# A change to a kernel

A Trainium2 kernel in raw Bass. Each change is traced through the code before it is run; then its result is given, and at the end why.

## The inputs

The reference program's inputs, by name, type and shape:

~~~text
L0_attn_x: float32 [8, 1024, 256]
L0_attn_Wq: float32 [256, 256]
L0_attn_Wk: float32 [256, 256]
L0_attn_Wv: float32 [256, 256]
L0_attn_Wo: float32 [256, 256]
L0_attn_Wa: float32 [256, 16]
L0_attn_ba: float32 [16]
L0_attn_Wb: float32 [256, 16]
L0_attn_bb: float32 [16]
L0_attn_Wgd: float32 [256, 128]
L0_attn_Wgu: float32 [128, 256]
L0_attn_rms_w: float32 [16, 16]
L0_attn_qcw: float32 [256, 4]
L0_attn_qcb: float32 [256]
L0_attn_kcw: float32 [256, 4]
L0_attn_kcb: float32 [256]
L0_attn_vcw: float32 [256, 4]
L0_attn_vcb: float32 [256]
L0_ffn_gate_w: float32 [256, 8]
L0_ffn_w1: float32 [8, 256, 512]
L0_ffn_b1: float32 [8, 512]
L0_ffn_ln1_g: float32 [8, 512]
L0_ffn_ln1_b: float32 [8, 512]
L0_ffn_w2: float32 [8, 512, 256]
L0_ffn_b2: float32 [8, 256]
L0_ffn_ln_g: float32 [256]
L0_ffn_ln_b: float32 [256]
~~~

## The kernel

This version passes the check below. Parts that the changes do not touch are left out, as marked.

~~~python
from contextlib import ExitStack
import concourse.bass as bass
from concourse import mybir
F32 = mybir.dt.float32
F16 = mybir.dt.float16
I32 = mybir.dt.int32
ALU = mybir.AluOpType
ACT = mybir.ActivationFunctionType
AX = mybir.AxisListType.X
P = 128
B, T, D = 8, 1024, 256
H, DH = 16, 16
E, HID = 8, 512
TB = 128
NB = T // TB
KC = D // P
MC = HID // P
TAPS = 4
HALO = TAPS - 1
GRP = 3 * KC
HB = B // 2
HT = HB * TB
NG = NB * B
NTOK = NG * P
ROWS = 512
TILES = 2 * NTOK // ROWS + E - 1
SLOTS = TILES * ROWS
XW = D + 1
BIG = 32768.0
RING = 4
FRING = 8
UNITS = 2 * GRP + 2 + 2 + 4
STORED = UNITS - 2
CH = 4
NCH = TB // CH
PAIRS = CH * (CH - 1) // 2
PAIRD = PAIRS + CH
QG = 2
NQ = NCH // QG
POOL_TAPS = 3
QRING = 4
STEPS = 12
Q_UNITS = {49: 1, 50: 2, 53: 3, 58: 4, 61: 5, 62: 6, 64: 7, 66: 8, 68: 9, 70: 10, 71: 11, 76: 12, 80: 13, 82: 14, 83: 15, 84: 16,
     114: 17, 119: 18, 121: 19, 123: 20, 125: 21, 126: 22, 128: 23, 130: 24, 132: 25, 137: 26, 140: 27, 142: 28, 144: 29,
     146: 30, 147: 31, 148: 32}
Q_SCATTER = 44
Q_HALVES = {0: 45, 1: 46, 2: 48, 14: 49, 15: 50, 16: 51, 17: 52, 18: 53, 19: 54, 20: 55, 21: 56, 22: 57, 23: 58, 24: 59, 25: 61, 26:
     62, 27: 64, 40: 65, 41: 66, 42: 67, 43: 68, 44: 69, 45: 71, 46: 72, 47: 73, 48: 74, 49: 75, 50: 76, 51: 77, 52: 78, 53:
     80, 65: 81, 66: 82, 67: 83, 68: 84, 69: 85, 70: 86, 71: 87, 72: 88, 73: 89, 74: 90, 75: 91, 76: 92, 77: 93}
Q_NORM = 113
Q_TILES = {0: 95, 1: 96, 18: 97, 19: 98, 21: 99, 23: 100, 25: 101, 27: 102, 29: 103, 31: 104, 32: 105, 34: 106, 36: 107, 38: 108,
     40: 109, 42: 110, 44: 111, 45: 112, 62: 113}
Q_LAST = {0: 115, 1: 116, 3: 117, 6: 118, 8: 119, 11: 120, 13: 121, 16: 122, 18: 123, 21: 124, 23: 125, 26: 126, 28: 127, 30: 128}
LN_EPS = 1e-5
RMS_EPS = 1e-6
NORM_MIN = 1e-12
MAGIC = float(0x5F3759DF)
def bass_delta_moe(nc, x, wqkv, cw, wab, wgd, wgu, wo, gate, w1, w2, b2, rows, cols, out):
    ctx = ExitStack()
    with ctx:
        def sb(name, shape, dt=F32):
            return ctx.enter_context(nc.sbuf_tensor(name, shape, dt))
        def ps(name, shape, dt=F32):
            return ctx.enter_context(nc.psum_tensor(name, shape, dt))
        def sem(name):
            return ctx.enter_context(nc.semaphore(name))
        def dram(name, shape, dt=F32):
            return nc.dram_tensor(name, shape, dt, kind="Internal").ap()
        qkv_dram = dram("qkv_scratch", (NB, 3, B, H * DH, TB))
        ab_dram = dram("ab_scratch", (NB, 2, B, H, TB))
        o_dram = dram("o_scratch", (NB, B, H * DH, TB))
        gate_dram = dram("gate_scratch", (NB, KC, P, B * TB))
        xn_dram = dram("xn_scratch", (NG, P, D))
        xh_dram = dram("xh_scratch", (NG, P, D))
        xs_dram = dram("xs_scratch", (SLOTS, XW))
        ys_dram = dram("ys_scratch", (SLOTS, D))
        z_dram = dram("z_scratch", (NG, P, D))
        ecol_dram = dram("ecol_scratch", (E, P, 2 * MC))
        b1_dram = dram("b1_scratch", (E, HID))
        brow_dram = dram("brow_scratch", (E, 2, HID + D), F16)
# ... lines 81 to 90 left out
        WPW = KC * TAPS * 3 * D
        wp_flat = sb("wp", [P, 2 * WPW], F16)
# ... lines 93 to 99 left out
        wo_sb = sb("wo_sb", [P, KC, D])
# ... lines 101 to 104 left out
        NCOL = cols.shape[1]
# ... lines 106 to 109 left out
        ECOL = 3 * MC
# ... lines 111 to 116 left out
        x_in = row_flat[:, 0:RING * D].rearrange("p (r d) -> p r d", r=RING)
        xn_row = row_flat[:, RING * D:2 * RING * D].rearrange("p (r d) -> p r d", r=RING)
        rowpair = row_flat[:, :].rearrange("p (r a w) -> p r a w", r=RING, a=2)
        xhl = sb("xhl", [P, RING, 2 * D], F16)
# ... lines 121 to 124 left out
        xT_flat = sb("xT", [P, 2 * 2 * KC * B * (HALO + TB)], F16)
# ... lines 126 to 130 left out
        o_out = sb("o_out", [P, DH, TB])
        prod_q = sb("prod_q", [P, QRING, QG * CH * DH * DH])
        q_flat = prod_q[:, :, :].rearrange("p h x -> p (h x)")
        og_parts = q_flat[:, 0:4 * HT].rearrange("p (n c) -> p n c", n=4)
        og = wp_flat[:, 2 * KC * B * TB:4 * KC * B * TB].bitcast(F32).rearrange("p (k c) -> p k c", k=KC)
        shifted = og_parts[:, 0, :].rearrange("p (g e) -> p g e", e=E)
        expd = og_parts[:, 1, :].rearrange("p (g e) -> p g e", e=E)
        tot = og_parts[:, 2, :].rearrange("p (e g) -> p e g", e=E)
# ... lines 139 to 163 left out
        CSQ = CH * DH * DH
# ... lines 165 to 178 left out
        HG = NG // 4
# ... lines 180 to 185 left out
        XTW = 2 * 2 * KC * ROWS
# ... lines 187 to 197 left out
        act_sb = passing[:, 2 * HID:2 * HID + 2 * MC * 2 * P].rearrange("p (a m t) -> p a m t", a=2, m=MC)
        y_sb = row_flat[:, 0:4 * D].rearrange("p (u c d) -> p u c d", u=2, c=2)
        fstat = sb("fstat", [P, RING, 6])
        s_sb = xT_flat[:, 0:4 * D].bitcast(F32).rearrange("p (a d) -> p a d", a=2)
        oT_v = wp_flat[:, 0:2 * KC * B * TB].bitcast(F32).rearrange("p (g b t) -> p g b t", g=KC, b=B)
        x_ps = ps("x_ps", [P, 2, HT], F16)
        h_ps = ps("h_ps", [P, 2, HT])
# ... lines 205 to 211 left out
        def unit_ps(i):
            return h_ps[:, i, :] if i < 2 else t_ps[:, 2 * (i - 2):2 * (i - 1), :].rearrange("p a b -> p (a b)")
        xtr_ps = x_ps[:, 0, :].rearrange("p (h k t) -> p h k t", h=2, k=KC)
        so_ps = (y_ps[:, 0, :], h_ps[:, 0, 0:D])
# ... lines 216 to 222 left out
        pair_in0 pair_in1 pair_in2 pair_in3 pair_w scat0 scat1 scat2 scat3
        xe_in0 xe_in1 w1_e0 w1_e1 w2_e0 w2_e1 x_tr x_ev wt_done h_full sq_done var_done r_done t_done t_tr g_done y_full y_ev y_out0 y_out1
        fx_in0 fx_in1 fx_in2 fx_in3 fx_in4 fx_in5 fx_in6 fx_in7 ga0 ga1 ga2 ga3 ga4 ga5 ga6 ga7 fsum fneg fctr fsum2 fvar frstd z_norm fmul z_ready z_silu
        z_out0 z_out1 z_out2 z_out3
        og_in oT_in og_done s_full s_free ax_in0 ax_in1 ax_in2 ax_in3 a_mul res_done out0 out1 out2 out3""".split()
        s = {n: sem(n) for n in names}
        def ring(name, n=RING):
            return [s[f"{name}{i}"] for i in range(n)]
        x_in_s, xn_out_s, xh_out_s, stage_out_s = ring("x_in"), ring("xn_out"), ring("xh_out"), ring("stage_out")
        pair_in_s, scat_s, fx_in_s, ga_s = ring("pair_in"), ring("scat"), ring("fx_in", FRING), ring("ga", FRING)
        z_out_s, ax_in_s, out_s = ring("z_out"), ring("ax_in"), ring("out")
        w1_raw_s, w1_out_s = ring("w1_raw", 4), ring("w1_out", 2)
        xe_in_s, w1_e_s, w2_e_s, y_out_s = ring("xe_in", 2), ring("w1_e", 2), ring("w2_e", 2), ring("y_out", 2)
        N_CONST = 10
        N_IN = 9
        N_STORE = NB * STORED
        def stage_index(tau, w):
            return tau * STORED + (w if w < 2 * GRP else w - 2)
# ... lines 241 to 251 left out
        wtap_v = qg[:, :, :, :].rearrange("p n i c -> p (n i c)")[:, 0:3 * D]
        def f_in(g):
            return (x_in, xn_row)[g % FRING // RING][:, g % RING, :]
        block = ctx.enter_context(nc.Block())
        def tile_of(dram_, n):
            tau, b = n // B, n % B
            return dram_[b, tau * TB:(tau + 1) * TB, :]
        @block.sync
        def _(sp):
            sp.dma_start(cols_sb[:, :], cols).then_inc(s["w_in"], 16)
            for n in range(RING):
                sp.dma_start(x_in[:, n, :], tile_of(x, n)).then_inc(x_in_s[n], 16)
            sp.dma_start(taps_b, cw.rearrange("(o k) c -> o k c", o=1).broadcast_to([P, TAPS, 3 * D])).then_inc(s["w_in"], 16)
            sp.dma_start(wqkv_raw, wqkv.rearrange("(k p) c -> p k c", p=P)).then_inc(s["w_in"], 16)
# ... lines 266 to 268 left out
            sp.dma_start(wgu_sb[:, :], wgu).then_inc(s["w_in"], 16)
            sp.dma_start(wo_sb[:, :, :], wo.rearrange("(k p) c -> p k c", p=P)).then_inc(s["w_in"], 16)
            sp.dma_start(rows_sb[:, :, :], rows.rearrange("(o r) d -> o r d", o=1).broadcast_to([P, 2, D])).then_inc(s["w_in"], 16)
            def w1_load(e):
                for k in range(KC):
                    r = (e % 2) * KC + k
                    sp.dma_start(w1_raw[:, r, :], w1[e, k * P:(k + 1) * P, :]).then_inc(w1_raw_s[r], 16)
            def w1_store(e):
                sp.wait_ge(s["w1_split"], e + 1)
                sp.dma_start(w1_dram[e], w1_parts[:, e % 2, :, :, :].rearrange("p h k c -> p (h k c)")).then_inc(w1_out_s[e % 2], 16)
                if e + 2 < E:
                    w1_load(e + 2)
# ... lines 281 to 287 left out
            def row_step(n):
                sl = n % RING
                sp.wait_ge(s["xn_ready"], n + 1)
                if n + RING < NG:
                    sp.dma_start(x_in[:, sl, :], tile_of(x, n + RING)).then_inc(x_in_s[sl], 16)
                sp.dma_start(xn_dram[n], xn_row[:, sl, :]).then_inc(xn_out_s[sl], 16)
                sp.wait_ge(s["xlo_ready"], n + 1)
                sp.dma_start(xh_dram[n], xhl[:, sl, :].bitcast(F32)).then_inc(xh_out_s[sl], 16)
            def unit_store(tau, w):
                if 2 * GRP <= w < 2 * GRP + 2:
# ... lines 298 to 315 left out
            def stage_total(slot, upto):
                n = 0
                for i in range(slot, upto, RING):
                    w = i % STORED
                    n += 32 if 2 * GRP <= w < 2 * GRP + 2 else 16
                return n
            def load_heads(tau):
                for sl in range(RING):
                    sp.wait_ge(stage_out_s[sl], stage_total(sl, tau * STORED + 2 * GRP + 2))
                if tau >= 1:
                    sp.wait_ge(s["heads_free"], tau)
                for src, dst in ((1, 0), (0, 1), (2, 2)):
                    sp.dma_start(kqv[:, dst, :, :].rearrange("p d t -> p (d t)"),
                                 qkv_dram[tau, src].rearrange("b (h d) t -> (b h) (d t)", h=H)).then_inc(s["heads_in"], 16)
                for which, dst in ((0, decay[:, :]), (1, beta[:, :])):
                    sp.dma_start(dst, ab_dram[tau, which].rearrange("b h t -> (b h) t")).then_inc(s["heads_in"], 16)
            def store_o(tau):
                sp.wait_ge(s["o_ready"], tau + 1)
                sp.dma_start(o_dram[tau].rearrange("b (h j) t -> (b h) (j t)", h=H),
                             o_out[:, :, :].rearrange("p j t -> p (j t)")).then_inc(s["o_out"], 16)
# ... lines 336 to 372 left out
            def pair_load(g):
                sl = g % RING
                if g >= RING:
                    sp.wait_ge(scat_s[sl], g // RING * 32)
                for a in range(2):
                    sp.dma_start(rowpair[:, sl, a, 0:D], xh_dram[g]).then_inc(pair_in_s[sl], 16)
# ... lines 379 to 392 left out
            def load_rows(k):
                sl = k % 2
                if k >= 2:
                    sp.wait_ge(s["x_tr"], 2 * (k - 1))
                    sp.wait_ge(s["wt_done"], k - 1)
                sp.dma_start(x_e[:, sl, :, :], xs_dram.rearrange("(k c p) w -> k p c w", c=MC, p=P)[k]).then_inc(xe_in_s[sl], 16)
# ... lines 399 to 414 left out
            def store_y(u):
                sp.wait_ge(s["y_ev"], 2 * u + 2)
                sp.dma_start(ys_view[u], y_sb[:, u % 2, :, :]).then_inc(y_out_s[u % 2], 16)
# ... lines 418 to 439 left out
            def xn_load(g):
                if g >= FRING:
                    sp.wait_ge(s["z_silu"], g - FRING + 1)
                sp.dma_start(f_in(g), xn_dram[g]).then_inc(fx_in_s[g % FRING], 16)
            for r in range(2):
                sp.wait_ge(y_out_s[r], TILES * 16)
            for g in range(FRING):
                xn_load(g)
            for g in range(NG):
                if g == 6:
                    store_o(5)
                if g == 16:
                    load_heads(7)
                if g == 56:
                    store_o(6)
                sp.wait_ge(s["z_silu"], g + 1)
                sp.dma_start(z_dram[g], xhl[:, g % RING, :].bitcast(F32)).then_inc(z_out_s[g % RING], 16)
                if g + FRING < NG:
                    xn_load(g + FRING)
            for sl in range(RING):
                sp.wait_ge(z_out_s[sl], NG // RING * 16)
            def res_load(g):
                sl = g % RING
                if g >= RING:
                    sp.wait_ge(s["res_done"], g - RING + 1)
                sp.dma_start(x_in[:, sl, :], tile_of(x, g)).then_inc(ax_in_s[sl], 16)
                sp.dma_start(xn_row[:, sl, :], z_dram[g]).then_inc(ax_in_s[sl], 16)
            for g in range(RING):
                res_load(g)
            for tau in range(NB):
                if tau > 0:
                    sp.wait_ge(s["s_full"], tau * B)
                sp.dma_start(og[:, :, :], gate_dram[tau].rearrange("g p t -> p g t")).then_inc(s["og_in"], 16)
                if tau == NB - 1:
                    store_o(tau)
                sp.wait_ge(s["o_out"], (tau + 1) * 16)
                if tau > 0:
                    sp.wait_ge(s["og_done"], tau * 2)
                for g in range(KC):
                    sp.dma_start(oT_v[:, g, :, :], o_dram[tau].rearrange("b (g c) t -> g c b t", g=KC)[g]).then_inc(s["oT_in"], 16)
                for b in range(B):
                    n = tau * B + b
                    sp.wait_ge(s["res_done"], n + 1)
                    sp.dma_start(tile_of(out, n), xhl[:, n % RING, :].bitcast(F32)).then_inc(out_s[n % RING], 16)
                    if n + RING < NG:
                        res_load(n + RING)
            for sl in range(RING):
                sp.wait_ge(out_s[sl], NG // RING * 16)
        @block.tensor
        def _(pe):
            def split3(out_, w_hi, w_lo, x_hi, x_lo, n, of):
                parts = ((w_hi, x_hi), (w_hi, x_lo), (w_lo, x_hi))
                for i, (a_, b_) in enumerate(parts):
                    last = nc.tensor.matmul(out_, a_, b_, start=(n == 0 and i == 0), stop=(n == of - 1 and i == 2))
                return last
# ... lines 495 to 498 left out
            def transposes(n):
                sl = n % RING
                pe.wait_ge(s["xlo_ready"], n + 1)
                if n >= 1:
                    pe.wait_ge(s["tr_free"], n)
                for h in range(2):
                    for k in range(KC):
                        last = nc.tensor.transpose(xtr_ps[:, h, k, :], xhl[:, sl, h * D + k * P:h * D + (k + 1) * P], ident16[:, :])
                last.then_inc(s["tr_full"], 1)
            def xpart(tau, h, k, half):
                return xT[:, tau % 2, h, k, half * HB:(half + 1) * HB, HALO:]
            def unit(tau, w):
# ... lines 511 to 532 left out
                else:
                    half, g = (w - 2 * GRP - 4) // 2, w % 2
                    pe.wait_ge(s["gd_ready"], tau * 2 + half + 1)
                    last = nc.tensor.matmul(o_, wgu_sb[:, g * P:(g + 1) * P], gd_sb[:, half, :], start=True, stop=True)
                last.then_inc(s["u_full"], 1)
            nq = [0]
            def queries(upto):
                while nq[0] < upto:
                    q = nq[0]
                    src = prod_q[:, q % QRING, :].rearrange("p (k i x) -> p k i x", k=QG, i=DH)
                    pe.wait_ge(s["pq_full"], QG * (q + 1))
                    if q > 0:
                        pe.wait_ge(s["q_free"], q)
                    for i in range(DH):
                        last = nc.tensor.matmul(q_ps[:, 0:QG * DH * CH].rearrange("p (k x) -> p k x", k=QG), ident[:, :], src[:, :, i, :], start=i == 0, stop=i == DH - 1)
                    last.then_inc(s["q_full"], 1)
                    nq[0] = q + 1
# ... lines 550 to 576 left out
            def rows_in(k, j):
                sl = k % 2
                pe.wait_ge(xe_in_s[sl], 16 * (k // 2 + 1))
                if k == 0 and j == 0:
                    pe.wait_ge(s["tr_free"], NG)
                else:
                    pe.wait_ge(s["x_ev"], 2 * k + j)
                for h in range(2):
                    for c in range(MC):
                        last = nc.tensor.transpose(x_ps[:, h, c * P:(c + 1) * P],
                                                   x_e16[:, sl, c, h * D + j * P:h * D + (j + 1) * P], ident16[:, :])
                last.then_inc(s["x_tr"], 1)
            def hidden(u):
# ... lines 590 to 594 left out
                for c in range(2):
# ... lines 596 to 598 left out
                    for j in range(KC):
                        for i, (h, wh) in enumerate(((0, 0), (0, 1), (1, 0))):
                            nc.tensor.matmul(h_ps[:, c, :], xt_e[:, sl, j, h, r], w1_sb[:, sl, wh, j, :],
                                             start=j == 0 and i == 0, stop=False)
                    nc.tensor.matmul(h_ps[:, c, :], ones16[:, :], brow1[:, sl, :], start=False, stop=True).then_inc(s["h_full"], 1)
            def turn(u):
                if u >= 1:
                    pe.wait_ge(s["g_done"], MC * u)
                for c in range(2):
                    pe.wait_ge(s["t_done"], 2 * u + c + 1)
                    for m in range(MC):
                        last = nc.tensor.transpose(t_ps[:, m, c * P:(c + 1) * P], t_sb[:, c, m * P:(m + 1) * P], ident[:, :])
                        if c == 1:
                            last.then_inc(s["t_tr"], 1)
                        elif m == MC - 1:
                            last.then_inc(s["t_tr"], 1)
            def expert_out(u):
                k = u // 2
# ... lines 617 to 621 left out
                for c in range(2):
                    for m in range(MC):
                        if c == 0:
                            pe.wait_ge(s["g_done"], MC * u + m + 1)
                        nc.tensor.matmul(y_ps[:, c, :], act_sb[:, u % 2, m, c * P:(c + 1) * P], w2_sb[:, sl, m, :],
                                         start=m == 0, stop=False)
                    nc.tensor.matmul(y_ps[:, c, :], ones16[:, :], brow2[:, sl, :], start=False, stop=True).then_inc(s["y_full"], 1)
            queries(Q_SCATTER)
            for j in range(KC):
# ... lines 631 to 641 left out
                    rows_in(u // 2 + 1, 1)
            pe.wait_ge(s["y_ev"], 4 * TILES)
            pe.wait_ge(s["tables_done"], 1)
            queries(Q_NORM)
            for n in range(NG):
                tau, b = n // B, n % B
                if b % HB == 0:
                    pe.wait_ge(s["og_done"], tau * 2 + b // HB + 1)
                if n >= 2:
                    pe.wait_ge(s["s_free"], n - 1)
                for g in range(KC):
                    last = nc.tensor.matmul(so_ps[n % 2], og[:, g, b * P:(b + 1) * P], wo_sb[:, g, :], start=g == 0, stop=g == KC - 1)
                last.then_inc(s["s_full"], 1)
                queries(Q_LAST.get(n, 0))
        @block.scalar
        def _(act):
            A = nc.scalar.activation
            act.wait_ge(s["const_ready"], N_CONST)
            act.wait_ge(s["w_in"], N_IN * 16)
            def stats(n):
                sl = n % RING
                act.wait_ge(x_in_s[sl], (n // RING + 1) * 16)
                if n >= RING:
                    act.wait_ge(s["xn_ready"], n - RING + 1)
                A(junk[:, :], x_in[:, sl, :], ACT.Identity, accum_out=stat[:, sl, 0:1]).then_inc(s["xsum"], 1)
                act.wait_ge(s["xsum"], n + 1)
                A(stat[:, sl, 1:2], stat[:, sl, 0:1], ACT.Copy, scale=-1.0 / D).then_inc(s["xneg"], 1)
                act.wait_ge(s["xneg"], n + 1)
                A(x_in[:, sl, :], x_in[:, sl, :], ACT.Identity, bias=stat[:, sl, 1:2]).then_inc(s["xctr"], 1)
                act.wait_ge(s["xctr"], n + 1)
                A(junk[:, :], x_in[:, sl, :], ACT.Square, accum_out=stat[:, sl, 2:3]).then_inc(s["xsq"], 1)
                act.wait_ge(s["xsq"], n + 1)
                A(stat[:, sl, 3:4], stat[:, sl, 2:3], ACT.Copy, scale=1.0 / D, bias=LN_EPS).then_inc(s["xstat"], 1)
            def norm(n):
                sl = n % RING
                act.wait_ge(s["xpow"], n + 1)
                if n >= RING:
                    act.wait_ge(xn_out_s[sl], n // RING * 16)
                    act.wait_ge(xh_out_s[sl], n // RING * 16)
                    act.wait_ge(s["tr_full"], n - RING + 1)
                A(xn_row[:, sl, :], x_in[:, sl, :], ACT.Copy, scale=stat[:, sl, 4:5]).then_inc(s["xn_ready"], 1)
                act.wait_ge(s["xn_ready"], n + 1)
                A(xhl[:, sl, 0:D], xn_row[:, sl, :], ACT.Copy).then_inc(s["xhi_ready"], 1)
            def columns(n):
                tau, b = n // B, n % B
                act.wait_ge(s["tr_full"], n + 1)
                if tau >= 2 and b == 0:
                    act.wait_ge(s["u_full"], (tau - 1) * UNITS - 4)
                    act.wait_ge(s["halo_done"], tau)
                A(xT[:, tau % 2, :, :, b, HALO:].rearrange("p h k t -> p (h k) t"),
                  xtr_ps[:, :, :, :].rearrange("p h k t -> p (h k) t"), ACT.Copy).then_inc(s["tr_free"], 1)
            def unit(tau, w):
                i = tau * UNITS + w
                o_ = unit_ps(i % 4)
                act.wait_ge(s["u_full"], i + 1)
                if 2 * GRP <= w < 2 * GRP + 2:
                    half = w - 2 * GRP
                    if tau > 0:
                        act.wait_ge(s["u_full"], (tau - 1) * UNITS + 2 * GRP + 4 + 2 * half + 2)
                    ins = A(gd_sb[:, half, :], o_, ACT.Silu)
                    ins.then_inc(s["u_free"], 1)
# ... lines 703 to 714 left out
            def stage_total(slot, upto):
                n = 0
                for i in range(slot, upto, RING):
                    w = i % STORED
                    n += 32 if 2 * GRP <= w < 2 * GRP + 2 else 16
                return n
            nq = [0]
            def takes(upto):
                while nq[0] < upto:
                    q = nq[0]
                    m = q % NQ
                    act.wait_ge(s["q_full"], q + 1)
                    act.wait_ge(s["chain"], STEPS * QG * (q + 1))
                    A(oj[:, m * QG:(m + 1) * QG, :, :].rearrange("p n j c -> p (n j c)"),
                      q_ps[:, 0:QG * DH * CH], ACT.Copy).then_inc(s["q_free"], 1)
                    nq[0] = q + 1
# ... lines 731 to 782 left out
            def gelu(u):
                k = u // 2
                sl = k % 2
                if u % 2 == 0:
                    act.wait_ge(w2_e_s[sl], 48 * (k // 2 + 1))
                if u >= 2:
                    act.wait_ge(s["y_full"], 2 * (u - 1))
                for m in range(MC):
                    act.wait_ge(s["t_tr"], 5 * u + (m // 2) * 2 + 3)
                    A(act_sb[:, u % 2, m, :], t_ps[:, m, :], ACT.Gelu, bias=ecol_sb[:, sl, 1, m:m + 1],
                      scale=ecol_sb[:, sl, 0, m:m + 1]).then_inc(s["g_done"], 1)
            def out_ev(u):
                k, hf = u // 2, u % 2
                if u >= 2:
                    act.wait_ge(y_out_s[u % 2], 16 * (u // 2))
                for c in range(2):
                    act.wait_ge(s["y_full"], 2 * u + 2)
                    A(y_sb[:, u % 2, c, :], y_ps[:, c, :], ACT.Copy, scale=w_slot[:, k % 2, 2 * hf + c:2 * hf + c + 1]).then_inc(s["y_ev"], 1)
            act.wait_ge(s["zero_out"], TILES * 16)
            act.wait_ge(s["brow_out"], 16)
# ... lines 803 to 806 left out
            for sl in range(RING):
                act.wait_ge(stage_out_s[sl], stage_total(sl, NB * STORED))
            takes(Q_SCATTER)
            rows_ev(0, (0, 1))
# ... lines 811 to 821 left out
            def fstats(g):
                sl = g % RING
                st = fstat[:, sl, :]
                act.wait_ge(ga_s[g % FRING], 32 * (g // FRING + 1))
                A(junk[:, :], f_in(g), ACT.Identity, accum_out=st[:, 0:1]).then_inc(s["fsum"], 1)
                act.wait_ge(s["fsum"], g + 1)
                A(st[:, 1:2], st[:, 0:1], ACT.Copy, scale=-1.0 / D).then_inc(s["fneg"], 1)
                act.wait_ge(s["fneg"], g + 1)
                A(f_in(g), f_in(g), ACT.Identity, bias=st[:, 1:2]).then_inc(s["fctr"], 1)
                act.wait_ge(s["fctr"], g + 1)
                A(junk[:, :], f_in(g), ACT.Square, accum_out=st[:, 2:3]).then_inc(s["fsum2"], 1)
                act.wait_ge(s["fsum2"], g + 1)
                A(st[:, 3:4], st[:, 2:3], ACT.Copy, scale=1.0 / D, bias=LN_EPS).then_inc(s["fvar"], 1)
            def fscale(g):
                sl = g % RING
                act.wait_ge(s["frstd"], g + 1)
                A(f_in(g), f_in(g), ACT.Copy, scale=fstat[:, sl, 4:5]).then_inc(s["z_norm"], 1)
            def fsilu(g):
                sl = g % RING
                act.wait_ge(s["z_ready"], g + 1)
                if g >= RING:
                    act.wait_ge(z_out_s[sl], g // RING * 16)
                A(xhl[:, sl, :].bitcast(F32), f_in(g), ACT.Silu).then_inc(s["z_silu"], 1)
            for i in range(NG + 2):
                if i < NG:
                    fstats(i)
                if 1 <= i < NG + 1:
                    fscale(i - 1)
                if i >= 2:
                    fsilu(i - 2)
                takes(Q_TILES.get(i, 0))
            takes(Q_NORM)
            for n in range(NG):
                act.wait_ge(s["s_full"], n + 1)
                if n >= 2:
                    act.wait_ge(s["a_mul"], n - 1)
                A(s_sb[:, n % 2, :], so_ps[n % 2], ACT.Copy).then_inc(s["s_free"], 1)
                takes(Q_LAST.get(n, 0))
        @block.gpsimd
        def _(pool):
            G = nc.gpsimd
# ... lines 863 to 878 left out
            n = 0
            def split(hi, lo, full):
                nonlocal n
                G.tensor_copy(hi, full).then_inc(s["wsplit"], 1)
                pool.wait_ge(s["wsplit"], n + 1)
                G.tensor_tensor(lo, full, hi, ALU.subtract).then_inc(s["wsplit"], 1)
                n += 2
            def halo(tau):
                par = tau % 2
                if tau > 0:
                    pool.wait_ge(s["tr_free"], tau * B)
                if tau >= 2:
                    pool.wait_ge(s["u_full"], (tau - 1) * UNITS - 4)
                G.tensor_copy(xT[:, par, :, :, :, 0:HALO].rearrange("p h k b t -> p (h k b) t"),
                              xT[:, 1 - par, :, :, :, TB:].rearrange("p h k b t -> p (h k b) t")).then_inc(s["halo_done"], 1)
            def rstd_of(n):
                sl = n % RING
                pool.wait_ge(s["xstat"], n + 1)
                G.tensor_tensor(stat[:, sl, 4:5], stat[:, sl, 3:4], minus_half[:, 0:1], ALU.pow).then_inc(s["xpow"], 1)
            def low(n):
                sl = n % RING
                pool.wait_ge(s["xhi_ready"], n + 1)
                G.tensor_tensor(xhl[:, sl, D:2 * D], xn_row[:, sl, :], xhl[:, sl, 0:D], ALU.subtract).then_inc(s["xlo_ready"], 1)
            G.memset(xT[:, 1, :, :, :, TB:], 0.0).then_inc(s["wsplit"], 1)
            n += 1
            pool.wait_ge(s["wsplit"], n)
# ... lines 905 to 965 left out
            for q in range(4 * TILES):
                c = slice(q % 8, q % 8 + 1)
                pool.wait_ge(s["sq_done"], q + 1)
                if q >= 8:
                    pool.wait_ge(s["t_done"], q - 7)
                G.tensor_scalar(svar[:, c], ssq[:, c], 1.0 / HID, LN_EPS, ALU.mult, ALU.add).then_inc(s["var_done"], 1)
                pool.wait_ge(s["var_done"], q + 1)
                G.tensor_tensor(srstd[:, c], svar[:, c], minus_half[:, 0:1], ALU.pow).then_inc(s["r_done"], 1)
            for q in range(2):
                pool.wait_ge(y_out_s[q], TILES * 16)
            def gather(g, a):
                sl = g % FRING
                if a == 0:
                    pool.wait_ge(fx_in_s[sl], 16 * (g // FRING + 1))
                else:
                    pool.wait_ge(ga_s[sl], 32 * (g // FRING) + 16)
                G.indirect_dma_start(f_in(g), None, ys_dram, bass.IndirectOffsetOnAxis(posi[:, a, g:g + 1], 0),
                                     compute_op=ALU.add).then_inc(ga_s[sl], 16)
            def frstd(g):
                sl = g % RING
                pool.wait_ge(s["fvar"], g + 1)
                G.tensor_tensor(fstat[:, sl, 4:5], fstat[:, sl, 3:4], minus_half[:, 0:1], ALU.pow).then_inc(s["frstd"], 1)
            def affine(g):
                sl = g % RING
                pool.wait_ge(s["z_norm"], g + 1)
                G.tensor_tensor(f_in(g), f_in(g), rows_sb[:, 0, :], ALU.mult).then_inc(s["fmul"], 1)
                pool.wait_ge(s["fmul"], g + 1)
                G.tensor_tensor(f_in(g), f_in(g), rows_sb[:, 1, :], ALU.add).then_inc(s["z_ready"], 1)
            for g in range(5):
                gather(g, 0)
            for g in range(4):
                gather(g, 1)
            for i in range(NG + 1):
                if i < NG:
                    frstd(i)
                if i >= 1:
                    affine(i - 1)
                if 4 <= i + 3 < NG:
                    gather(i + 3, 1)
                if 5 <= i + 4 < NG:
                    gather(i + 4, 0)
            for n in range(NG):
                tau, b = n // B, n % B
                sl = n % RING
                if b == 0:
                    pool.wait_ge(s["og_in"], 16 * (tau + 1))
                    pool.wait_ge(s["oT_in"], 32 * (tau + 1))
                    for half in range(2):
                        r = slice(half * HT, (half + 1) * HT)
                        G.tensor_tensor(og[:, :, r], og[:, :, r],
                                        oT_v[:, :, half * HB:(half + 1) * HB, :].rearrange("p g b t -> p g (b t)"), ALU.mult).then_inc(s["og_done"], 1)
                pool.wait_ge(ax_in_s[sl], 32 * (n // RING + 1))
                pool.wait_ge(s["s_free"], n + 1)
                G.tensor_tensor(xn_row[:, sl, :], xn_row[:, sl, :], s_sb[:, n % 2, :], ALU.mult).then_inc(s["a_mul"], 1)
                pool.wait_ge(s["a_mul"], n + 1)
                if n >= RING:
                    pool.wait_ge(out_s[sl], n // RING * 16)
                G.tensor_tensor(xhl[:, sl, :].bitcast(F32), xn_row[:, sl, :], x_in[:, sl, :], ALU.add).then_inc(s["res_done"], 1)
        @block.vector
        def _(dve):
            V = nc.vector
            d = [0]
            def setup(ins):
                ins.then_inc(s["dsetup"], 1)
                d[0] += 1
                dve.wait_ge(s["dsetup"], d[0])
# ... lines 1032 to 1069 left out
            def go(ins):
                ins.then_inc(s["dgate"], 1)
                gn[0] += 1
                dve.wait_ge(s["dgate"], gn[0])
            def last_of(ap, n):
                shape = list(ap.shape) + [n]
                return ap.rearrange("p a (b o) -> p a b o", o=1).broadcast_to(shape) if len(ap.shape) == 3 else \
                    ap.rearrange("p (a o) -> p a o", o=1).broadcast_to(shape)
# ... lines 1078 to 1097 left out
            def flat(ap):
                return ap.rearrange("p a b -> p (a b)")
            def dispatch():
# ... lines 1101 to 1108 left out
                NT = NTOK // ROWS
# ... lines 1110 to 1136 left out
            def pre(ins):
                ins.then_inc(s["prepared"], 1)
                pn[0] += 1
                return pn[0]
            def pre_done(k_):
                dve.wait_ge(s["prepared"], k_)
            def sum_rows(buf, rows_, cols_, out_):
                r = rows_
                while r > 1:
                    r //= 2
                    lo = buf[:, 0:r * cols_]
                    k_ = pre(V.tensor_tensor(out_ if r == 1 else lo, lo, buf[:, r * cols_:2 * r * cols_], ALU.add))
                    pre_done(k_)
            def newton(r_, sq_, x_):
                pre_done(pre(V.tensor_scalar(r_.bitcast(I32), x_.bitcast(I32), -0.5, MAGIC, ALU.mult, ALU.add)))
                for _ in range(3):
                    pre_done(pre(V.scalar_tensor_tensor(out=sq_, in0=r_, scalar=-0.5, in1=r_, op0=ALU.mult, op1=ALU.mult)))
                    pre_done(pre(V.tensor_tensor(sq_, sq_, x_, ALU.mult)))
                    pre_done(pre(V.scalar_tensor_tensor(out=r_, in0=sq_, scalar=1.5, in1=r_, op0=ALU.add, op1=ALU.mult)))
            def bc_mid(ap, n):
                return ap.rearrange("p a (o b) -> p a o b", o=1).broadcast_to([P, ap.shape[1], n, ap.shape[2]])
# ... lines 1158 to 1209 left out
                def over_d(ap):
                    return ap.rearrange("p (o n) c -> p o n c", o=1).broadcast_to([P, DH, NCH, CH])
# ... lines 1212 to 1231 left out
            def step(ins):
                ins.then_inc(s["chain"], 1)
                cn[0] += 1
                return cn[0]
            def chain_done(k_):
                dve.wait_ge(s["chain"], k_)
            HJ = DH // 2
            CJI = [P, HJ, CH, DH]
            JIC = [P, HJ, DH, CH]
            def half(ap, h):
                n_ = ap.shape[-1] // 2
                return ap[:, h * n_:(h + 1) * n_]
# ... lines 1244 to 1250 left out
            def w_prod(n, h):
                chain_done(at_s[h])
                at_w[h] = step(V.tensor_tensor(pw[h], bc_mid(st[h], CH),
                                               wu[:, n, :, 0:DH].rearrange("p (o c) i -> p o c i", o=1).broadcast_to(CJI), ALU.mult))
            def w_sum(n, h):
                chain_done(at_w[h])
                at_v[h] = step(V.tensor_reduce(vh[h], pw[h], AX, ALU.add))
            def u_of(n, h):
                chain_done(at_v[h])
                at_u[h] = step(V.tensor_tensor(uj[:, n, h * HJ:(h + 1) * HJ, :],
                                               wu[:, n, :, DH + h * HJ:DH + (h + 1) * HJ].rearrange("p c j -> p j c"), vh[h], ALU.subtract))
            def ku_prod(n, h):
                chain_done(at_u[h])
                at_o[h] = step(V.tensor_tensor(po[h], kg[:, n, :, :].rearrange("p (o i) c -> p o i c", o=1).broadcast_to(JIC),
                                               bc_mid(uj[:, n, h * HJ:(h + 1) * HJ, :], DH), ALU.mult))
            def ku_sum(n, h):
                chain_done(at_o[h])
                at_d[h] = step(V.tensor_reduce(dl[h], po[h], AX, ALU.add))
            def next_state(n, h):
                chain_done(at_d[h])
                dve.wait_ge(s["pq_full"], at_q[0])
                at_s[h] = step(V.scalar_tensor_tensor(out=st[h], in0=st[h], scalar=gq[:, n, CH - 1:CH], in1=dl[h],
                                                      op0=ALU.mult, op1=ALU.add))
            def q_prod(tau, n):
                c = tau * NCH + n
                g, k = c // QG, c % QG
                chain_done(max(at_s[0], at_s[1]))
                if k == 0 and g >= QRING:
                    dve.wait_ge(s["q_full"], g - QRING + 1)
                dst = prod_q[:, g % QRING, k * CSQ:(k + 1) * CSQ].rearrange("p (i j c) -> p i j c", i=DH, j=DH)
                V.tensor_tensor(dst, last_of(state.rearrange("p j i -> p i j"), CH),
                                qg[:, n, :, :].rearrange("p i (o c) -> p i o c", o=1).broadcast_to([P, DH, DH, CH]),
                                ALU.mult).then_inc(s["pq_full"], 1)
                at_q[0] = c + 1
            def second_half(n, part):
                if part == 0:
                    ku_prod(n, 1)
                elif part == 1:
                    ku_sum(n, 1)
                else:
                    next_state(n, 1)
# ... lines 1292 to 1352 left out
def kernel(**inputs):
# ... lines 1354 to 1358 left out
    def by_partition(v, chunks):
        return v.reshape(chunks, P).T
# ... lines 1361 to 1377 left out
    for name, v in arrays.items():
        v = np.ascontiguousarray(v)
        maps[f"in_{name}"] = v
        args.append(nc.dram_tensor(f"in_{name}", v.shape, mybir.dt.from_np(v.dtype), kind="ExternalInput").ap())
    out = nc.dram_tensor("out_0", f["x"].shape, F32, kind="ExternalOutput").ap()
# ... lines 1383 to 1386 left out
~~~

## The check

Each version is built for the chip and then run in the instruction-level simulator with its race detector on. The run must end, and the outputs must be finite and agree with the reference within bounds. A version can fail by a data race, a semaphore race, a deadlock, NaN or inf, wrong values, a read of memory that it has not written, or a refusal by the build. The simulator fills memory that was never written with NaN and refuses most reads of bytes that still belong to an earlier tile.

## Change 1, to the kernel above

~~~diff
--- before.py
+++ after.py
@@ -47,10 +47,13 @@
 Q_HALVES = {0: 45, 1: 46, 2: 48, 14: 49, 15: 50, 16: 51, 17: 52, 18: 53, 19: 54, 20: 55, 21: 56, 22: 57, 23: 58, 24: 59, 25: 61, 26:
      62, 27: 64, 40: 65, 41: 66, 42: 67, 43: 68, 44: 69, 45: 71, 46: 72, 47: 73, 48: 74, 49: 75, 50: 76, 51: 77, 52: 78, 53:
      80, 65: 81, 66: 82, 67: 83, 68: 84, 69: 85, 70: 86, 71: 87, 72: 88, 73: 89, 74: 90, 75: 91, 76: 92, 77: 93}
-Q_NORM = 113
-Q_TILES = {0: 95, 1: 96, 18: 97, 19: 98, 21: 99, 23: 100, 25: 101, 27: 102, 29: 103, 31: 104, 32: 105, 34: 106, 36: 107, 38: 108,
-     40: 109, 42: 110, 44: 111, 45: 112, 62: 113}
-Q_LAST = {0: 115, 1: 116, 3: 117, 6: 118, 8: 119, 11: 120, 13: 121, 16: 122, 18: 123, 21: 124, 23: 125, 26: 126, 28: 127, 30: 128}
+Q_LAST = {0: 96, 12: 97, 14: 98, 15: 99, 16: 100, 18: 101, 19: 102, 21: 103, 22: 104, 23: 105, 25: 106, 26: 107, 27: 108, 29: 109,
+     30: 110, 31: 111, 32: 112, 45: 113, 46: 114, 47: 115, 49: 116, 50: 117, 51: 118, 53: 119, 54: 120, 55: 128}
+Q_TILES = {1: 96, 13: 97, 14: 98, 16: 99, 17: 100, 18: 101, 20: 102, 21: 103, 22: 104, 24: 105, 25: 106, 27: 107, 28: 108, 29: 109,
+     31: 110, 32: 111, 33: 112, 45: 113, 47: 114, 48: 115, 49: 116, 51: 117, 52: 118, 53: 119, 55: 120, 56: 121, 57: 122, 59:
+     123, 60: 124, 61: 125, 63: 126, 64: 127, 65: 128}
+G_STORE5, G_HEADS7, G_STORE6 = 4, 11, 36
+KEPT = NG - B
 LN_EPS = 1e-5
 RMS_EPS = 1e-6
 NORM_MIN = 1e-12
@@ -74,7 +77,6 @@
         xh_dram = dram("xh_scratch", (NG, P, D))
         xs_dram = dram("xs_scratch", (SLOTS, XW))
         ys_dram = dram("ys_scratch", (SLOTS, D))
-        z_dram = dram("z_scratch", (NG, P, D))
         ecol_dram = dram("ecol_scratch", (E, P, 2 * MC))
         b1_dram = dram("b1_scratch", (E, HID))
         brow_dram = dram("brow_scratch", (E, 2, HID + D), F16)
@@ -132,7 +134,7 @@
         prod_q = sb("prod_q", [P, QRING, QG * CH * DH * DH])
         q_flat = prod_q[:, :, :].rearrange("p h x -> p (h x)")
         og_parts = q_flat[:, 0:4 * HT].rearrange("p (n c) -> p n c", n=4)
-        og = wp_flat[:, 2 * KC * B * TB:4 * KC * B * TB].bitcast(F32).rearrange("p (k c) -> p k c", k=KC)
+        og = wp_flat[:, 2 * KC * B * TB:6 * KC * B * TB].bitcast(F32).rearrange("p (a k c) -> p a k c", a=2, k=KC)
         shifted = og_parts[:, 0, :].rearrange("p (g e) -> p g e", e=E)
         expd = og_parts[:, 1, :].rearrange("p (g e) -> p g e", e=E)
         tot = og_parts[:, 2, :].rearrange("p (e g) -> p e g", e=E)
@@ -198,7 +200,8 @@
         act_sb = passing[:, 2 * HID:2 * HID + 2 * MC * 2 * P].rearrange("p (a m t) -> p a m t", a=2, m=MC)
         y_sb = row_flat[:, 0:4 * D].rearrange("p (u c d) -> p u c d", u=2, c=2)
         fstat = sb("fstat", [P, RING, 6])
-        s_sb = xT_flat[:, 0:4 * D].bitcast(F32).rearrange("p (a d) -> p a d", a=2)
+        last = xT_flat[:, 0:2 * 16 * D].bitcast(F32).rearrange("p (r d) -> p r d", d=D)
+        s_sb, residual, z_kept = last[:, 0:RING, :], last[:, RING:2 * RING, :], last[:, 2 * RING:2 * RING + B, :]
         oT_v = wp_flat[:, 0:2 * KC * B * TB].bitcast(F32).rearrange("p (g b t) -> p g b t", g=KC, b=B)
         x_ps = ps("x_ps", [P, 2, HT], F16)
         h_ps = ps("h_ps", [P, 2, HT])
@@ -223,14 +226,13 @@
         pair_in0 pair_in1 pair_in2 pair_in3 pair_w scat0 scat1 scat2 scat3
         xe_in0 xe_in1 w1_e0 w1_e1 w2_e0 w2_e1 x_tr x_ev wt_done h_full sq_done var_done r_done t_done t_tr g_done y_full y_ev y_out0 y_out1
         fx_in0 fx_in1 fx_in2 fx_in3 fx_in4 fx_in5 fx_in6 fx_in7 ga0 ga1 ga2 ga3 ga4 ga5 ga6 ga7 fsum fneg fctr fsum2 fvar frstd z_norm fmul z_ready z_silu
-        z_out0 z_out1 z_out2 z_out3
-        og_in oT_in og_done s_full s_free ax_in0 ax_in1 ax_in2 ax_in3 a_mul res_done out0 out1 out2 out3""".split()
+        og_in0 og_in1 oT_in og_done s_full s_free ax_in0 ax_in1 ax_in2 ax_in3 a_mul res_done out0 out1 out2 out3""".split()
         s = {n: sem(n) for n in names}
         def ring(name, n=RING):
             return [s[f"{name}{i}"] for i in range(n)]
         x_in_s, xn_out_s, xh_out_s, stage_out_s = ring("x_in"), ring("xn_out"), ring("xh_out"), ring("stage_out")
         pair_in_s, scat_s, fx_in_s, ga_s = ring("pair_in"), ring("scat"), ring("fx_in", FRING), ring("ga", FRING)
-        z_out_s, ax_in_s, out_s = ring("z_out"), ring("ax_in"), ring("out")
+        ax_in_s, out_s = ring("ax_in"), ring("out")
         w1_raw_s, w1_out_s = ring("w1_raw", 4), ring("w1_out", 2)
         xe_in_s, w1_e_s, w2_e_s, y_out_s = ring("xe_in", 2), ring("w1_e", 2), ring("w2_e", 2), ring("y_out", 2)
         N_CONST = 10
@@ -252,6 +254,10 @@
         wtap_v = qg[:, :, :, :].rearrange("p n i c -> p (n i c)")[:, 0:3 * D]
         def f_in(g):
             return (x_in, xn_row)[g % FRING // RING][:, g % RING, :]
+        def z_of(g):
+            return xhl[:, g % RING, :].bitcast(F32) if g < KEPT else z_kept[:, g - KEPT, :]
+        def residual_of(g):
+            return residual[:, g % RING, :] if g < KEPT else f_in(g)
         block = ctx.enter_context(nc.Block())
         def tile_of(dram_, n):
             tau, b = n // B, n % B
@@ -441,48 +447,58 @@
                 if g >= FRING:
                     sp.wait_ge(s["z_silu"], g - FRING + 1)
                 sp.dma_start(f_in(g), xn_dram[g]).then_inc(fx_in_s[g % FRING], 16)
+            def res_load(g):
+                if g < KEPT:
+                    if g >= RING:
+                        sp.wait_ge(s["res_done"], g - RING + 1)
+                    sp.dma_start(residual_of(g), tile_of(x, g)).then_inc(ax_in_s[g % RING], 16)
+                else:
+                    sp.wait_ge(s["z_silu"], g + 1)
+                    sp.dma_start(residual_of(g), tile_of(x, g)).then_inc(fx_in_s[g % FRING], 16)
+            def out_store(g):
+                sp.wait_ge(s["res_done"], g + 1)
+                sp.dma_start(tile_of(out, g), z_of(g)).then_inc(out_s[g % RING], 16)
+            def og_load(tau):
+                if tau >= 2:
+                    sp.wait_ge(s["s_full"], (tau - 1) * B)
+                sp.dma_start(og[:, tau % 2, :, :], gate_dram[tau].rearrange("g p t -> p g t")).then_inc(s[f"og_in{tau % 2}"], 16)
+            def oT_load(tau):
+                sp.wait_ge(s["o_out"], (tau + 1) * 16)
+                sp.wait_ge(s["og_done"], tau * 2)
+                for g in range(KC):
+                    sp.dma_start(oT_v[:, g, :, :], o_dram[tau].rearrange("b (g c) t -> g c b t", g=KC)[g]).then_inc(s["oT_in"], 16)
             for r in range(2):
                 sp.wait_ge(y_out_s[r], TILES * 16)
             for g in range(FRING):
                 xn_load(g)
+            oT_load(0)
+            og_load(0)
+            for g in range(RING):
+                res_load(g)
+            og_load(1)
             for g in range(NG):
-                if g == 6:
-                    store_o(5)
-                if g == 16:
-                    load_heads(7)
-                if g == 56:
-                    store_o(6)
-                sp.wait_ge(s["z_silu"], g + 1)
-                sp.dma_start(z_dram[g], xhl[:, g % RING, :].bitcast(F32)).then_inc(z_out_s[g % RING], 16)
                 if g + FRING < NG:
                     xn_load(g + FRING)
-            for sl in range(RING):
-                sp.wait_ge(z_out_s[sl], NG // RING * 16)
-            def res_load(g):
-                sl = g % RING
-                if g >= RING:
-                    sp.wait_ge(s["res_done"], g - RING + 1)
-                sp.dma_start(x_in[:, sl, :], tile_of(x, g)).then_inc(ax_in_s[sl], 16)
-                sp.dma_start(xn_row[:, sl, :], z_dram[g]).then_inc(ax_in_s[sl], 16)
-            for g in range(RING):
-                res_load(g)
-            for tau in range(NB):
-                if tau > 0:
-                    sp.wait_ge(s["s_full"], tau * B)
-                sp.dma_start(og[:, :, :], gate_dram[tau].rearrange("g p t -> p g t")).then_inc(s["og_in"], 16)
-                if tau == NB - 1:
-                    store_o(tau)
-                sp.wait_ge(s["o_out"], (tau + 1) * 16)
-                if tau > 0:
-                    sp.wait_ge(s["og_done"], tau * 2)
-                for g in range(KC):
-                    sp.dma_start(oT_v[:, g, :, :], o_dram[tau].rearrange("b (g c) t -> g c b t", g=KC)[g]).then_inc(s["oT_in"], 16)
-                for b in range(B):
-                    n = tau * B + b
-                    sp.wait_ge(s["res_done"], n + 1)
-                    sp.dma_start(tile_of(out, n), xhl[:, n % RING, :].bitcast(F32)).then_inc(out_s[n % RING], 16)
-                    if n + RING < NG:
-                        res_load(n + RING)
+                if 3 <= g < KEPT + 3:
+                    out_store(g - 3)
+                    if g + 1 < KEPT:
+                        res_load(g + 1)
+                if g % B == HB and g // B + 1 < NB - 1:
+                    oT_load(g // B + 1)
+                if g % B == 2 and 2 <= g // B + 1 < NB:
+                    og_load(g // B + 1)
+                if g == G_STORE5:
+                    store_o(5)
+                if g == G_HEADS7:
+                    load_heads(7)
+                if g == G_STORE6:
+                    store_o(6)
+                if g >= KEPT:
+                    res_load(g)
+            store_o(NB - 1)
+            oT_load(NB - 1)
+            for g in range(KEPT, NG):
+                out_store(g)
             for sl in range(RING):
                 sp.wait_ge(out_s[sl], NG // RING * 16)
         @block.tensor
@@ -642,7 +658,6 @@
                     rows_in(u // 2 + 1, 1)
             pe.wait_ge(s["y_ev"], 4 * TILES)
             pe.wait_ge(s["tables_done"], 1)
-            queries(Q_NORM)
             for n in range(NG):
                 tau, b = n // B, n % B
                 if b % HB == 0:
@@ -650,7 +665,7 @@
                 if n >= 2:
                     pe.wait_ge(s["s_free"], n - 1)
                 for g in range(KC):
-                    last = nc.tensor.matmul(so_ps[n % 2], og[:, g, b * P:(b + 1) * P], wo_sb[:, g, :], start=g == 0, stop=g == KC - 1)
+                    last = nc.tensor.matmul(so_ps[n % 2], og[:, tau % 2, g, b * P:(b + 1) * P], wo_sb[:, g, :], start=g == 0, stop=g == KC - 1)
                 last.then_inc(s["s_full"], 1)
                 queries(Q_LAST.get(n, 0))
         @block.scalar
@@ -837,11 +852,15 @@
                 act.wait_ge(s["frstd"], g + 1)
                 A(f_in(g), f_in(g), ACT.Copy, scale=fstat[:, sl, 4:5]).then_inc(s["z_norm"], 1)
             def fsilu(g):
-                sl = g % RING
                 act.wait_ge(s["z_ready"], g + 1)
-                if g >= RING:
-                    act.wait_ge(z_out_s[sl], g // RING * 16)
-                A(xhl[:, sl, :].bitcast(F32), f_in(g), ACT.Silu).then_inc(s["z_silu"], 1)
+                if RING <= g < KEPT:
+                    act.wait_ge(out_s[g % RING], g // RING * 16)
+                A(z_of(g), f_in(g), ACT.Silu).then_inc(s["z_silu"], 1)
+            def attention_ev(n):
+                act.wait_ge(s["s_full"], n + 1)
+                if n >= RING:
+                    act.wait_ge(s["a_mul"], n - RING + 1)
+                A(s_sb[:, n % RING, :], so_ps[n % 2], ACT.Copy).then_inc(s["s_free"], 1)
             for i in range(NG + 2):
                 if i < NG:
                     fstats(i)
@@ -849,14 +868,12 @@
                     fscale(i - 1)
                 if i >= 2:
                     fsilu(i - 2)
+                if 3 <= i < KEPT + 3:
+                    attention_ev(i - 3)
                 takes(Q_TILES.get(i, 0))
-            takes(Q_NORM)
-            for n in range(NG):
-                act.wait_ge(s["s_full"], n + 1)
-                if n >= 2:
-                    act.wait_ge(s["a_mul"], n - 1)
-                A(s_sb[:, n % 2, :], so_ps[n % 2], ACT.Copy).then_inc(s["s_free"], 1)
-                takes(Q_LAST.get(n, 0))
+            takes(NB * NQ)
+            for n in range(KEPT, NG):
+                attention_ev(n)
         @block.gpsimd
         def _(pool):
             G = nc.gpsimd
@@ -991,36 +1008,45 @@
                 G.tensor_tensor(f_in(g), f_in(g), rows_sb[:, 0, :], ALU.mult).then_inc(s["fmul"], 1)
                 pool.wait_ge(s["fmul"], g + 1)
                 G.tensor_tensor(f_in(g), f_in(g), rows_sb[:, 1, :], ALU.add).then_inc(s["z_ready"], 1)
+            def gated(tau, half):
+                pool.wait_ge(s[f"og_in{tau % 2}"], 16 * (tau // 2 + 1))
+                pool.wait_ge(s["oT_in"], 32 * (tau + 1))
+                r = slice(half * HT, (half + 1) * HT)
+                G.tensor_tensor(og[:, tau % 2, :, r], og[:, tau % 2, :, r],
+                                oT_v[:, :, half * HB:(half + 1) * HB, :].rearrange("p g b t -> p g (b t)"), ALU.mult).then_inc(s["og_done"], 1)
+            def product(n):
+                pool.wait_ge(s["z_silu"], n + 1)
+                pool.wait_ge(s["s_free"], n + 1)
+                G.tensor_tensor(z_of(n), z_of(n), s_sb[:, n % RING, :], ALU.mult).then_inc(s["a_mul"], 1)
+                pool.wait_ge(s["a_mul"], n + 1)
+                if n < KEPT:
+                    pool.wait_ge(ax_in_s[n % RING], 16 * (n // RING + 1))
+                else:
+                    pool.wait_ge(fx_in_s[n % FRING], 16 * (NG // FRING + 1))
+                G.tensor_tensor(z_of(n), z_of(n), residual_of(n), ALU.add).then_inc(s["res_done"], 1)
             for g in range(5):
                 gather(g, 0)
             for g in range(4):
                 gather(g, 1)
+            for half in range(2):
+                gated(0, half)
             for i in range(NG + 1):
                 if i < NG:
                     frstd(i)
+                if 4 <= i + 3 < NG:
+                    gather(i + 3, 1)
                 if i >= 1:
                     affine(i - 1)
-                if 4 <= i + 3 < NG:
-                    gather(i + 3, 1)
                 if 5 <= i + 4 < NG:
                     gather(i + 4, 0)
-            for n in range(NG):
-                tau, b = n // B, n % B
-                sl = n % RING
-                if b == 0:
-                    pool.wait_ge(s["og_in"], 16 * (tau + 1))
-                    pool.wait_ge(s["oT_in"], 32 * (tau + 1))
-                    for half in range(2):
-                        r = slice(half * HT, (half + 1) * HT)
-                        G.tensor_tensor(og[:, :, r], og[:, :, r],
-                                        oT_v[:, :, half * HB:(half + 1) * HB, :].rearrange("p g b t -> p g (b t)"), ALU.mult).then_inc(s["og_done"], 1)
-                pool.wait_ge(ax_in_s[sl], 32 * (n // RING + 1))
-                pool.wait_ge(s["s_free"], n + 1)
-                G.tensor_tensor(xn_row[:, sl, :], xn_row[:, sl, :], s_sb[:, n % 2, :], ALU.mult).then_inc(s["a_mul"], 1)
-                pool.wait_ge(s["a_mul"], n + 1)
-                if n >= RING:
-                    pool.wait_ge(out_s[sl], n // RING * 16)
-                G.tensor_tensor(xhl[:, sl, :].bitcast(F32), xn_row[:, sl, :], x_in[:, sl, :], ALU.add).then_inc(s["res_done"], 1)
+                if i % HB == HB - 1 and B <= i + 1 < KEPT:
+                    gated((i + 1) // B, (i + 1) // HB % 2)
+                if 4 <= i < KEPT + 4:
+                    product(i - 4)
+            for half in range(2):
+                gated(NB - 1, half)
+            for n in range(KEPT, NG):
+                product(n)
         @block.vector
         def _(dve):
             V = nc.vector
~~~

### Trace

1. Hunks in order.
 - Constants: `Q_NORM` goes, `Q_LAST` and `Q_TILES` are new, and `G_STORE5/HEADS7/STORE6` = 4, 11, 36. `KEPT` = 56, since NG = 64.
 - `z_dram` is dropped.
 - `og` becomes two buffers in `wp_flat`, halves 4096 to 12288.
 - `last` views `xT_flat`: `s_sb` 4 rows, `residual` 4 rows, `z_kept` 8 rows.
 - Semaphores: `z_out*` go, `og_in` splits into `og_in0/1`.
 - `z_of` and `residual_of` are added.
 - SP: the second phase merges into the norm loop, with `res_load`, `out_store`, `og_load`, `oT_load`.
 - PE: `queries(Q_NORM)` is removed; the matmul reads `og[:, tau % 2]`.
 - ACT: `fsilu` writes `z_of`; `attention_ev(i - 3)` moves into the loop; the tail is `takes(NB * NQ)` and 8 evictions.
 - Pool: `gated` and `product` move into the loop; gather a=1 moves before `affine`.

2. Extents. `WPW` = 2·4·3·256 = 6144, so `wp_flat` has 12288 elements and `og` ends at 6·2·8·128 = 12288. `xT_flat` has 2·2·2·8·131 = 16768 elements; `last` uses 8192, giving 16 rows of 256 fp32: 4+4+8. Both fit. No SBUF allocation grows.

3. Name `last`: does it shadow? The PE functions assign their own `last` before use, and the views were taken earlier. No effect.

4. Slots of z and out. `fsilu(g)` writes `xhl[g % 4]` after `act.wait_ge(out_s[g % RING], g // RING * 16)`. For g = 4 that is 16, from `out_store(0)` at SP g = 3; for g = 55 it is 208, from `out_store(51)` at SP g = 54. Tiles 56 to 63 go to `z_kept`. Each slot ends at 16 stores = 256, as the last wait asks. Counts agree.

5. Residual counts. `res_load(g + 1)` at SP g waits `res_done` g-2, which frees that slot. For g ≥ 56 the x tile replaces `f_in(g)` after `z_silu` g+1. The slot then has 8 xn loads plus 1, or 144 = 16·(64//8 + 1). `product` waits for exactly that.

6. `og` reuse. `og_load(2)` at SP g = 10 waits `s_full` 8, so PE has finished tau 0 in buffer 0. `oT_load(1)` at g = 4 waits `og_done` 2, so both halves of tau 0 have been multiplied. `gated(1, 0)` at Pool i = 7 waits `og_in1` 16 and `oT_in` 64. The Trainium skill, "DMA: Bandwidth & Descriptors", says only the full increment means the data has landed. Here 64 is the sum of all issued DMAs, and the second pair is issued after the first was waited for. Closed.

7. Does the SP/ACT/Pool loop close on itself? ACT i = 6 (`fsilu(4)`) needs `out_store(0)` at SP g = 3. That needs `z_silu` 4 (ACT i = 5) and `res_done` 1 (Pool i = 4), whose `s_free` 1 comes from ACT i = 3. All are earlier, so no cycle.

8. `store_o(5)` at SP g = 4 waits for tau 5, queries up to 96. PE issues them after n = 0 and ACT takes them at i = 1. PE n = 0 needs only `og_done` 1, from the prologue `gated(0, 0)`. The two alternate through `q_full`/`q_free`, with no eviction needed in between. Closed.

9. Query tables against the new eviction order. Is PE able to issue each query by the time ACT blocks on it? PE at n first executes `pe.wait_ge(s["s_free"], n - 1)`, then matmuls, then `queries(Q_LAST.get(n, 0))`. ACT at i runs `attention_ev(i - 3)`, then `takes(Q_TILES.get(i, 0))`. After the eviction at i, `s_free` is i-2, so PE may pass n only when n-1 ≤ i-2, that is n ≤ i-1. An entry taken at i must be issued at n ≤ i-1.

10. Entry 97: PE n = 12, ACT i = 13. `s_free` at i = 13 is 11, and n = 12 needs 11. PE passes, issues query index 96, and ACT takes it.

11. Entry 98: `14: 98` stands in both tables. At ACT i = 14, `attention_ev(11)` brings `s_free` to 12. Then `takes(98)` runs q = 97 and executes `act.wait_ge(s["q_full"], q + 1)`, a wait for 98.
 - PE passes n = 12 (needs 11) and n = 13 (needs 12). `Q_LAST` has no key 13, so it issues nothing.
 - At n = 14 PE waits `s_free` 13 before its matmul, and query index 97 stands after that matmul.
 - The thirteenth increment comes from `attention_ev(12)` at ACT i = 15, behind the blocked `takes`.

12. Could another line issue query index 97 earlier? `queries` alone increments `q_full`, and it runs up to a bound. The earlier tables reach at most 93 (`Q_HALVES`), and the final loop gives 96 at n = 0 and 97 at n = 12. Nor does another line increment `s_free`: the old eviction loop is gone. The removed `queries(Q_NORM)` / `takes(Q_NORM)` pair used to finish 113 before any eviction, which kept these waits apart. PE and ACT therefore wait on each other.

13. Does anything upstream loosen this? In `wait_ge(s_free, n - 1)` the value for n = 14 is 13, while evictions 0 to 11 are 12 increments. There is no off-by-one escape. Entries 101 (18/18), 103 (21/21) and 104 (22/22) have the same shape further on.

14. Remaining places. `attention_ev(n)` waits `a_mul` n-3, which is right for four `s_sb` slots. `store_o(6)` at SP g = 36 would need take 112 at ACT i = 33, which is earlier. New operands on Pool are all SBUF, so the rule against GpSimd touching PSUM is kept. Lines of `tables`, `chunk` and `finish` are left out; none of the verdict rests on them.

15. Weighing. Buffers, counts and DMA semaphores close wherever the printed lines decide them. The wait pair of step 11 depends on no timing: ACT holds at i = 14 for `q_full` 98 and PE holds at n = 14 for `s_free` 13. SP and Pool then run dry behind them. The forecast is a deadlock between the tensor and scalar queues, met on every schedule.

Verdict before the run: it deadlocks (chance of passing: 4 in 100).

### Result

The version deadlocked.

~~~text
DeadlockException: Deadlock detected!
simulate(): machine quiescent with 18 timeline(s) still parked — deadlock:
  Core 0: ACT waits for PE, PE waits for ACT.
  Core 0: ACT is stuck at I-18317 (EventSemaphore, just before kernel.py:743): q_full (Sem161) is 97 and must be >= 98. PE I-12787 (Matmult, kernel.py:563) would add 1, but comes 18 instructions after I-12768, where PE is stuck; 30 more instructions would add to it.
  Core 0: PE is stuck at I-12768 (Matmult, kernel.py:668): s_free (Sem233) is 12 and must be >= 13. ACT I-18336 (Activation, kernel.py:863) would add 1, but comes 11 instructions after I-18317, where ACT is stuck; 51 more instructions would add to it.
  Core 0: SP is stuck at I-2829 (DMACopy, kernel.py:449): z_s
~~~

## Trying a fix

Step 11 found it: ACT waits for q_full 98 at 97, PE for s_free 13 at 12. Steps 9 and 13 give the bound. Nine entries break it: 98, 101, 103, 104, 106, 109, 113, 116, 119. Moving each `Q_TILES` key one later meets it and leaves PE's order unchanged.

~~~diff
--- before.py
+++ after.py
@@ -50,6 +50,6 @@
 Q_LAST = {0: 96, 12: 97, 14: 98, 15: 99, 16: 100, 18: 101, 19: 102, 21: 103, 22: 104, 23: 105, 25: 106, 26: 107, 27: 108, 29: 109,
      30: 110, 31: 111, 32: 112, 45: 113, 46: 114, 47: 115, 49: 116, 50: 117, 51: 118, 53: 119, 54: 120, 55: 128}
-Q_TILES = {1: 96, 13: 97, 14: 98, 16: 99, 17: 100, 18: 101, 20: 102, 21: 103, 22: 104, 24: 105, 25: 106, 27: 107, 28: 108, 29: 109,
-     31: 110, 32: 111, 33: 112, 45: 113, 47: 114, 48: 115, 49: 116, 51: 117, 52: 118, 53: 119, 55: 120, 56: 121, 57: 122, 59:
+Q_TILES = {1: 96, 13: 97, 15: 98, 16: 99, 17: 100, 19: 101, 20: 102, 22: 103, 23: 104, 24: 105, 26: 106, 27: 107, 28: 108, 30: 109,
+     31: 110, 32: 111, 33: 112, 46: 113, 47: 114, 48: 115, 50: 116, 51: 117, 52: 118, 54: 119, 55: 120, 56: 121, 57: 122, 59:
      123, 60: 124, 61: 125, 63: 126, 64: 127, 65: 128}
 G_STORE5, G_HEADS7, G_STORE6 = 4, 11, 36
~~~

At `i` = 15 `attention_ev(12)` raises `s_free` to 13, so PE passes `n` = 14 and issues query index 97 before ACT must take it. Every other entry now keeps `n` ≤ `i` - 1, and no take is so late that PE blocks an eviction ACT needs first. Entry 112 stays at 33, ahead of `store_o(6)`. The remaining risk is a race or wait in left-out lines that the early deadlock hid, above all in the reused `wp_flat` and `xT_flat`. Chance of passing: 84 in 100.

The patched version passed the check.

The run confirms that no schedule entry now closes a cycle and that nothing later in the merged loop fails the check; the patched version was not run on a chip. The patch cures the fault and keeps the whole change. With it ACT takes nine queries one turn later, behind one more eviction. Lowering the nine `Q_LAST` keys by one instead is another place to mend; no run tested that, nor any moved entry alone.

## Why change 1 failed

The rule comes from the code: each queue runs in program order, `so_ps` has two buffers, and ACT evicts tile `i` - 3 before its takes at `i`. So, once PE waits on `s_free` (from `n` = 2), an entry of the loop works only if its PE index is at most its ACT index less one. Before the change one `Q_LAST` served both final loops, and ACT evicted tile n before the takes of n, so equal keys were right. The Trainium skill, in "Debugging Trainium Hangs", names unsatisfiable semaphore waits as a cause of hangs, so a chip would hang too (not run).

The trace in hindsight. The forecast of a deadlock was right, and steps 9 to 11 decided it. Step 2 is false in one number: "2·2·2·8·131 = 16768 elements". The product is 64·131 = 8384. `last` takes 8192 of them, so it still fits, with 192 to spare instead of about half the buffer. Step 13's further entries 101, 103 and 104 are real but incomplete: 106, 109, 113, 116 and 119 have the same shape, and the patched version holds none of it. The deciding lines are all printed.

To carry over. When two queues follow separate hand-written schedule tables inside loops that also hand buffers back and forth, compare the tables entry by entry against the lead that the buffer count and the place of the eviction allow; here PE's index must be at most ACT's index less one.
